# A change to a kernel

A Trainium2 kernel in raw Bass. Each change is traced through the code before it is run; then its result is given, and at the end why.

## The kernel

This version passes the check below.

~~~python
from contextlib import ExitStack
import concourse.bass as bass
from concourse import mybir
F32 = mybir.dt.float32
F32R = mybir.dt.float32r
I32 = mybir.dt.int32
ALU = mybir.AluOpType
ACT = mybir.ActivationFunctionType
P = 128
NF = 27
D = 128
B = 512
TILES = B // P
SLOTS = 32
QUADS = P // 4
ROWS = NF // 2
PAIRS = ROWS * NF
TP = 125
ROWS_1250 = (6, 12, 13, 14, 15, 19, 23, 24, 25)
ONEHOT = [0, 1, 2, 5, 8, 16, 18, 20, 21, 26, 25, 24]
CHUNKS = [10 if f in ROWS_1250 else 8 for f in ONEHOT]
CHUNKS_MAX = max(CHUNKS)
BASE = [sum(CHUNKS[:o]) for o in range(len(ONEHOT) + 1)]
GATHERED = [f for f in range(NF) if f not in ONEHOT]
SLOT_FEATURE = GATHERED + ONEHOT
NG, NO = len(GATHERED), len(ONEHOT)
HALVED = 2
GROUPS = (NG + 3) // 4
ONEHOT_CHUNKS = 12
SPLIT = 3
RAW = 7
RAW_CHUNKS = BASE[RAW]
RAW_AT = [BASE[o] % RAW_CHUNKS for o in range(NO)]
WARM_START = [2, 1]
SPREAD = 3
IDS_RING = 5
ROW_TILES = 3
FILLS = 4
FILL_QUADS = QUADS // FILLS
BANK_QUADS = QUADS // 2
BESIDE_LOOKUP = {4: "turn.0.0 turn.0.1", 6: "turn.0.2 turn.0.3", 9: "turn.1.0 turn.1.1"}
AFTER_LOOKUPS = """
dots.0.0 turn.1.2 dots.0.1 turn.1.3 dots.0.2 turn.2.0 dots.0.3 spread.0
turn.2.1 dots.1.0 lower.0 upper.0 turn.2.2 dots.1.1 fold.0 layer1.0 dots.1.2 more1.0 relu1.0 dots.1.3 spread.1
layer2.0 turn.2.3 lower.1 upper.1 more2.0 dots.2.0 fold.1 layer1.1 dots.2.1 more1.1 relu1.1 dots.2.2 layer2.1
dots.2.3 spread.2 more2.1 turn.3.0 turn.3.1 lower.2 upper.2 turn.3.2 fold.2 turn.3.3 layer1.2
dots.3.0 more1.2 relu1.2 dots.3.1 layer2.2 dots.3.2 more2.2 dots.3.3 spread.3 warm.6 lower.3 upper.3
fold.3 layer1.3 more1.3 relu1.3 layer2.3 more2.3
"""
def step(text):
    name, *at = text.split(".")
    return (name, *(int(a) for a in at))
def step_order():
    order = []
    for o in range(NO):
        order.append(("lookup", o))
        order += [step(text) for text in BESIDE_LOOKUP.get(o, "").split()]
    return order + [step(text) for text in AFTER_LOOKUPS.split()]
def group_slots(g):
    return range(4 * g, min(4 * g + 4, NG))
def table_parts(o):
    half = CHUNKS[o] // 2
    return [slice(0, half), slice(half, CHUNKS[o])] if o < HALVED else [slice(0, CHUNKS[o])]
def load_parts(o):
    return table_parts(o) if o == 0 else [slice(0, CHUNKS[o])]
def parts_through(o):
    return sum(len(table_parts(n)) for n in range(o + 1))
def fold_order():
    order = []
    for r in range(ROWS):
        for c in range(NF):
            order.append((14 + r, c) if c < 14 + r else (c - 13, r))
    return order
def dlrm_tower(nc, ids_pt, ids_oh, tables, tables_oh, dense_t, w1, b1, w2, b2, w3, out):
    N1, N2 = w1.shape[1], w2.shape[1]
    K1 = w1.shape[0]
    KT = (K1 + P - 1) // P
    KL = K1 - (KT - 1) * P
    ZL = PAIRS - (KT - 1) * P
    M1 = N1 // P
    with ExitStack() as ctx:
        def sb(name, shape, dt=F32):
            return ctx.enter_context(nc.sbuf_tensor(name, shape, dt))
        def ps(name, shape):
            return ctx.enter_context(nc.psum_tensor(name, shape, F32))
        def sem(name):
            return ctx.enter_context(nc.semaphore(name))
        ident = sb("ident", [P, P])
        fold_mask = sb("fold_mask", [P, ROWS, ROWS], I32)
        first_row = sb("first_row", [P, 2])
        select = sb("select", [SPREAD, SPREAD], F32R)
        ids_sb = sb("ids_sb", [P, TILES * NF], I32)
        ids_row = sb("ids_row", [SPREAD, B], I32)
        ids_flat = sb("ids_flat", [SPREAD, B], F32R)
        ids_all = sb("ids_all", [P, IDS_RING, B], I32)
        ids_rel = sb("ids_rel", [P, 2, B])
        rows = sb("rows", [P, ROW_TILES, NG, D])
        table = sb("table", [P, RAW_CHUNKS, D])
        table_hi = sb("table_hi", [P, SPLIT, CHUNKS_MAX, D], F32R)
        table_lo = sb("table_lo", [P, SPLIT, CHUNKS_MAX, D], F32R)
        onehot = sb("onehot", [P, ONEHOT_CHUNKS, B], F32R)
        emb_t = sb("emb_t", [P, TILES, QUADS, 4, NF])
        dots_t = sb("dots_t", [P, NF, SLOTS])
        fold = sb("fold", [P, ROWS, NF])
        feat_t = sb("feat_t", [P, KT, B])
        w1_sb = sb("w1_sb", [P, KT, N1])
        w2_sb = sb("w2_sb", [P, M1, N2])
        w3_sb = sb("w3_sb", [P, N2])
        b1_sb = sb("b1_sb", [P, M1])
        b2_sb = sb("b2_sb", [P, N2])
        h1 = sb("h1", [P, M1, P])
        h2 = sb("h2", [P, N2])
        h2_w3 = sb("h2_w3", [P, N2])
        y_sb = sb("y_sb", [P, TILES])
        emb_ps = ps("emb_ps", [P, 2, 512])
        dots_ps = ps("dots_ps", [P, 4, 512])
        layer_ps = [ps("layer_v_ps", [P, 512]), ps("layer_s_ps", [P, 512])]
        ids_in = sem("ids_in")
        ids_row_in = sem("ids_row_in")
        ids_cast = sem("ids_cast")
        ids_spread = sem("ids_spread")
        table_in = [[sem(f"table{o}_{part}_in") for part in range(len(load_parts(o)))] for o in range(NO)]
        ids_all_in = [sem(f"ids_all{o}_in") for o in range(SPREAD, NO)]
        ids_shifted = sem("ids_shifted")
        weights_in = sem("weights_in")
        hi_made = sem("hi_made")
        lo_made = sem("lo_made")
        rows_in = [[sem(f"rows{t}_{g}_in") for g in range(GROUPS)] for t in range(TILES)]
        consts_set = sem("consts_set")
        consts_made = sem("consts_made")
        mask_set = sem("mask_set")
        mask_made = sem("mask_made")
        onehot_made = sem("onehot_made")
        onehot_used = sem("onehot_used")
        lookup_copied = sem("lookup_copied")
        turned = sem("turned")
        turn_copied = sem("turn_copied")
        dots_filled = sem("dots_filled")
        dots_turned = sem("dots_turned")
        fold_base = sem("fold_base")
        fold_made = sem("fold_made")
        fold_copied = sem("fold_copied")
        last_fold_copied = sem("last_fold_copied")
        h1_summed = sem("h1_summed")
        h1_done_v = sem("h1_done_v")
        h1_done_s = sem("h1_done_s")
        h2_summed = sem("h2_summed")
        h2_biased = sem("h2_biased")
        y_done = sem("y_done")
        y_out = sem("y_out")
        order = step_order()
        emb_steps = [s for s in order if s[0] in ("turn", "fold")]
        emb_use = {step: n for n, step in enumerate(emb_steps)}
        def table_rows(o, chunks):
            return table[0:TP, RAW_AT[o] + chunks.start:RAW_AT[o] + chunks.stop, :]
        def hi_rows(o, chunks):
            return table_hi[0:TP, o % SPLIT, chunks, :]
        def lo_rows(o, chunks):
            return table_lo[0:TP, o % SPLIT, chunks, :]
        def lookup_ps(o):
            return dots_ps[:, o % 4, :]
        def fold_ps(t, k):
            n = emb_use["fold", t]
            if t == TILES - 1 and k == KT - 1:
                return emb_ps[:, (n + 1) % 2, 0:P]
            return emb_ps[:, n % 2, k * P:(k + 1) * P]
        def fold_ps_full(t):
            return emb_ps[:, emb_use["fold", t] % 2, 0:(KT - 1) * P].rearrange("p (k b) -> p k b", b=P)
        def h1_ps(t, n):
            if t == TILES - 1:
                return dots_ps[:, n, 0:P]
            return layer_ps[n % 2][:, n // 2 * P:(n // 2 + 1) * P]
        def h1_order(t):
            return list(range(M1)) if t == TILES - 1 else [*range(0, M1, 2), *range(1, M1, 2)]
        def h1_ready(t, n):
            own = h1_order(t).index(n if t == TILES - 1 else M1 - 2 + n % 2)
            return t * M1 + own + 1
        def dots_bank(t, i):
            return dots_ps[:, t % 2 * 2 + i // BANK_QUADS, :]
        def dots_rows(t, rows_of):
            return (dots_ps[:, t % 2 * 2:t % 2 * 2 + 2, 0:BANK_QUADS * NF]
                    .rearrange("p k (q g) -> p g k q", g=NF)[:, rows_of, :, :])
        def ids_ps(o):
            return layer_ps[o % 2]
        def h2_ps(t):
            return layer_ps[1][:, 2 * P:2 * P + N2]
        block = ctx.enter_context(nc.Block())
        def load_table(sp, o):
            for part, chunks in enumerate(load_parts(o)):
                sp.dma_start(table[:, RAW_AT[o] + chunks.start:RAW_AT[o] + chunks.stop, :],
                             tables_oh[o][:, chunks, :]).then_inc(table_in[o][part], 16)
        def load_ids(sp, o):
            if o >= SPREAD + IDS_RING:
                sp.wait_ge(ids_shifted, o - IDS_RING + 1)
            sp.dma_start(ids_all[:, (o - SPREAD) % IDS_RING, :],
                         ids_oh[o * B:(o + 1) * B].partition_broadcast(P)).then_inc(ids_all_in[o - SPREAD], 16)
        def load_weights(sp):
            sp.dma_start(w1_sb[:, 0:KT - 1, :],
                         w1[0:(KT - 1) * P, :].rearrange("(k p) n -> p k n", p=P)).then_inc(weights_in, 16)
            sp.dma_start(w1_sb[0:KL, KT - 1, :], w1[(KT - 1) * P:K1, :]).then_inc(weights_in, 16)
            sp.dma_start(w2_sb[:, :, :], w2.rearrange("(k p) n -> p k n", p=P)).then_inc(weights_in, 16)
            sp.dma_start(feat_t[ZL:KL, KT - 1, :], dense_t).then_inc(weights_in, 16)
            sp.dma_start(w3_sb[:, :], w3.partition_broadcast(P)).then_inc(weights_in, 16)
            sp.dma_start(b1_sb[:, :], b1).then_inc(weights_in, 16)
            sp.dma_start(b2_sb[:, :], b2.partition_broadcast(P)).then_inc(weights_in, 16)
        @block.sync
        def _(sp):
            sp.dma_start(ids_row[:, :],
                         ids_oh[0:SPREAD * B].rearrange("(o b) -> o b", b=B)).then_inc(ids_row_in, 16)
            for o in range(NO):
                if o >= SPREAD:
                    load_ids(sp, o)
                if o >= RAW:
                    sp.wait_ge(lo_made, parts_through(o - RAW + 1))
                load_table(sp, o)
            load_weights(sp)
            for t in range(TILES):
                sp.wait_ge(y_done, t + 1)
                sp.dma_start(out[t * P:(t + 1) * P, :], y_sb[:, t:t + 1]).then_inc(y_out, 16)
            sp.wait_ge(y_out, 16 * TILES)
        @block.gpsimd
        def _(pool):
            nc.gpsimd.memset(ident[:, :], 0.0).then_inc(consts_set, 1)
            nc.gpsimd.iota(first_row[:, 0:1], [[0, 1]], base=0, channel_multiplier=-8,
                           allow_small_or_imprecise_dtypes=True).then_inc(consts_made, 1)
            nc.gpsimd.iota(first_row[:, 1:2], [[0, 1]], base=0, channel_multiplier=-10,
                           allow_small_or_imprecise_dtypes=True).then_inc(consts_made, 1)
            pool.wait_ge(consts_set, 1)
            nc.gpsimd.affine_select(out=ident[:, :], in_=ident[:, :], compare_op=ALU.not_equal, fill=1.0,
                                    base=0, pattern=[[-1, P]], channel_multiplier=1).then_inc(consts_made, 1)
            nc.gpsimd.memset(fold_mask[:, :, :], 1).then_inc(mask_set, 1)
            pool.wait_ge(ids_in, 16)
            for t in range(TILES):
                if t == 1:
                    pool.wait_ge(mask_set, 1)
                    nc.gpsimd.affine_select(out=fold_mask[:, :, :], in_=fold_mask[:, :, :], compare_op=ALU.is_ge,
                                            fill=0.0, base=0, pattern=[[-1, ROWS], [1, ROWS]],
                                            channel_multiplier=0).then_inc(mask_made, 1)
                if t >= ROW_TILES:
                    pool.wait_ge(turned, emb_use["turn", t - ROW_TILES, GROUPS - 1] + 1)
                for g in range(GROUPS):
                    for slot in group_slots(g):
                        at = t * NF + SLOT_FEATURE[slot]
                        nc.gpsimd.indirect_dma_start(
                            rows[:, t % ROW_TILES, slot, :], None, tables[SLOT_FEATURE[slot]],
                            bass.IndirectOffsetOnAxis(ap=ids_sb[:, at:at + 1], axis=0)).then_inc(rows_in[t][g], 16)
        @block.tensor
        def _(pe):
            def warm_up(count):
                for _ in range(count):
                    nc.tensor.matmul(dots_ps[:, 0, 0:P], ident[:, :], ident[:, :], start=True, stop=True)
            def spread_ids(o):
                if o == 0:
                    pe.wait_ge(ids_cast, 2)
                if o >= 2:
                    pe.wait_ge(ids_shifted, o - 1)
                nc.tensor.matmul(ids_ps(o)[0:TP, :], select[:, o:o + 1].broadcast_to((SPREAD, TP)), ids_flat[:, :],
                                 start=True, stop=True).then_inc(ids_spread, 1)
            def lookup(o):
                if o >= 4:
                    pe.wait_ge(lookup_copied, o - 3)
                bank = lookup_ps(o)
                steps = [(half, part, c) for half in table_parts(o) for part in ("hi", "lo")
                         for c in range(half.start, half.stop)]
                if o >= HALVED:
                    steps = [(half, part, c) for half in table_parts(o)
                             for c in range(half.start, half.stop) for part in ("hi", "lo")]
                for n, (half, part, c) in enumerate(steps):
                    if c == half.start:
                        pe.wait_ge(hi_made if part == "hi" else lo_made,
                                   parts_through(o - 1) + table_parts(o).index(half) + 1)
                    if part == "hi":
                        pe.wait_ge(onehot_made, BASE[o] + c + 1)
                        rows_c = hi_rows(o, c)
                    else:
                        rows_c = lo_rows(o, c)
                    mm = nc.tensor.matmul(bank, rows_c, onehot[0:TP, (BASE[o] + c) % ONEHOT_CHUNKS, :],
                                          start=(n == 0), stop=(n == len(steps) - 1))
                    if part == "lo":
                        mm.then_inc(onehot_used, 1)
            def wait_copied(n):
                name, t = emb_steps[n][0:2]
                if name == "fold":
                    pe.wait_ge(fold_copied, t + 1)
                else:
                    pe.wait_ge(turn_copied, sum(s[0] == "turn" for s in emb_steps[0:n + 1]))
            def turn(t, g):
                n = emb_use["turn", t, g]
                if n >= 2:
                    wait_copied(n - 2)
                bank = emb_ps[:, n % 2, :]
                pe.wait_ge(rows_in[t][g], 16 * len(group_slots(g)))
                for i, slot in enumerate(group_slots(g)):
                    mm = nc.tensor.transpose(bank[:, i * P:(i + 1) * P],
                                             rows[:, t % ROW_TILES, slot, :], ident[:, :])
                mm.then_inc(turned, 1)
            def dots_fill(t, fill):
                if fill == 0:
                    pe.wait_ge(lookup_copied, NO)
                    wait_copied(emb_use["turn", t, GROUPS - 1])
                    if t >= 2:
                        pe.wait_ge(dots_turned, 2 * (t - 1))
                for i in range(fill * FILL_QUADS, (fill + 1) * FILL_QUADS):
                    at = i % BANK_QUADS * NF
                    for j in range(4):
                        mm = nc.tensor.matmul(dots_bank(t, i)[32 * j:32 * j + NF, at:at + NF],
                                              emb_t[:, t, i, j, :], emb_t[:, t, i, j, :],
                                              start=True, stop=True)
                mm.then_inc(dots_filled, 1)
            def turn_fold(t):
                pairs = fold[:, :, :].rearrange("p r c -> p (r c)")
                pe.wait_ge(fold_made, t + 1)
                n = emb_use["fold", t]
                wait_copied(n - 2)
                if t == TILES - 1:
                    wait_copied(n - 1)
                for k in range(KT):
                    m = min(P, PAIRS - k * P)
                    mm = nc.tensor.transpose(fold_ps(t, k)[0:m, :], pairs[:, k * P:k * P + m], ident[:, :])
                mm.then_inc(turned, 1)
            def layer1(t, half):
                if t == 0:
                    pe.wait_ge(weights_in, 16 * 7)
                if t < TILES - 1:
                    pe.wait_ge(fold_copied, t + 1)
                else:
                    pe.wait_ge(last_fold_copied, 1)
                if 1 <= t < TILES - 1 and half == 1:
                    pe.wait_ge(h2_biased, t)
                ks = [KT - 1, *range(KT - 1)]
                for n in h1_order(t)[half * M1 // 2:(half + 1) * M1 // 2]:
                    for k in ks:
                        if t == TILES - 1 and n == 0 and k < KT - 1:
                            pe.wait_ge(fold_copied, t + k + 1)
                        rows_k = P if k < KT - 1 else KL
                        mm = nc.tensor.matmul(h1_ps(t, n), w1_sb[0:rows_k, k, n * P:(n + 1) * P],
                                              feat_t[0:rows_k, k, t * P:(t + 1) * P],
                                              start=(k == ks[0]), stop=(k == ks[-1]))
                    mm.then_inc(h1_summed, 1)
            def layer2(t, half):
                if t == TILES - 1 and half == 0:
                    pe.wait_ge(h2_biased, t)
                if t < TILES - 1:
                    pe.wait_ge(h1_done_v, (t + 1) * M1 // 2)
                    pe.wait_ge(h1_done_s, (t + 1) * M1 // 2)
                ks = h1_order(t)
                for k in ks[half * M1 // 2:(half + 1) * M1 // 2]:
                    if t == TILES - 1:
                        pe.wait_ge((h1_done_v, h1_done_s)[k % 2], t * M1 // 2 + k // 2 + 1)
                    mm = nc.tensor.matmul(h2_ps(t), h1[:, k, :], w2_sb[:, k, :],
                                          start=(k == ks[0]), stop=(k == ks[-1]))
                if half == 1:
                    mm.then_inc(h2_summed, 1)
            pe.wait_ge(consts_made, 3)
            warm_up(WARM_START[0])
            spread_ids(0)
            spread_ids(1)
            warm_up(WARM_START[1])
            for step, *at in order:
                if step == "lookup":
                    if at[0] + 2 < SPREAD:
                        spread_ids(at[0] + 2)
                    lookup(*at)
                elif step == "turn":
                    turn(*at)
                elif step == "dots":
                    dots_fill(*at)
                elif step == "fold":
                    turn_fold(*at)
                elif step == "layer1":
                    layer1(*at, 0)
                elif step == "more1":
                    layer1(*at, 1)
                elif step == "layer2":
                    layer2(*at, 0)
                elif step == "more2":
                    layer2(*at, 1)
                elif step == "warm":
                    warm_up(*at)
        @block.scalar
        def _(act):
            act.dma_start(ids_sb[:, :], ids_pt).then_inc(ids_in, 16)
            def split_table(o):
                if o >= SPLIT:
                    act.wait_ge(onehot_used, BASE[o - SPLIT + 1])
                for part, chunks in enumerate(table_parts(o)):
                    act.wait_ge(table_in[o][min(part, len(load_parts(o)) - 1)], 16)
                    nc.scalar.copy(hi_rows(o, chunks), table_rows(o, chunks)).then_inc(hi_made, 1)
            def shift_ids(o):
                if o < SPREAD:
                    act.wait_ge(ids_spread, o + 1)
                    ids = ids_ps(o)
                else:
                    act.wait_ge(ids_all_in[o - SPREAD], 16)
                    ids = ids_all[:, (o - SPREAD) % IDS_RING, :]
                if o == 0:
                    act.wait_ge(consts_made, 3)
                if o >= 2:
                    act.wait_ge(onehot_made, BASE[o - 1])
                kind = (CHUNKS[o] == 10) * 1
                nc.scalar.activation(ids_rel[0:TP, o % 2, :], ids[0:TP, :], ACT.Identity,
                                     bias=first_row[0:TP, kind:kind + 1]).then_inc(ids_shifted, 1)
            def copy_lookup(o):
                act.wait_ge(onehot_used, BASE[o + 1])
                nc.scalar.copy(emb_t[:, :, :, :, NG + o].rearrange("d t i j -> d t j i"),
                               lookup_ps(o).rearrange("d (t j i) -> d t j i", j=4, i=QUADS)
                               ).then_inc(lookup_copied, 1)
            def copy_turned(t, g):
                use, n = emb_use["turn", t, g], len(group_slots(g))
                act.wait_ge(turned, use + 1)
                nc.scalar.copy(emb_t[:, t, :, :, 4 * g:4 * g + n].rearrange("d i j s -> d j i s"),
                               emb_ps[:, use % 2, 0:n * P].rearrange("d (s j i) -> d j i s", s=n, j=4)
                               ).then_inc(turn_copied, 1)
            def lower(t):
                act.wait_ge(dots_turned, 2 * t + 1)
                if t >= 1:
                    act.wait_ge(turned, emb_use["fold", t - 1] + 1)
                nc.scalar.copy(fold[:, :, :], dots_t[:, NF - ROWS:NF, 0:NF]).then_inc(fold_base, 1)
            def copy_last_fold(t):
                act.wait_ge(turned, emb_use["fold", t] + 1)
                nc.scalar.copy(feat_t[0:ZL, KT - 1, t * P:(t + 1) * P],
                               fold_ps(t, KT - 1)[0:ZL, :]).then_inc(last_fold_copied, 1)
            def layer1(t):
                if t == 0:
                    act.wait_ge(weights_in, 16 * 7)
                else:
                    act.wait_ge(h2_summed, t)
                for n in range(1, M1, 2):
                    act.wait_ge(h1_summed, h1_ready(t, n))
                    nc.scalar.activation(h1[:, n, :], h1_ps(t, n), ACT.Relu,
                                         bias=b1_sb[:, n:n + 1]).then_inc(h1_done_s, 1)
            for o in range(SPLIT):
                if o < 2:
                    shift_ids(o)
                split_table(o)
            for step, *at in order:
                if step == "lookup":
                    if at[0] + 2 < NO:
                        shift_ids(at[0] + 2)
                    copy_lookup(*at)
                    if at[0] + SPLIT < NO:
                        split_table(at[0] + SPLIT)
                elif step == "turn":
                    copy_turned(*at)
                elif step == "lower":
                    lower(*at)
                elif step == "fold" and at[0] == TILES - 1:
                    copy_last_fold(*at)
                elif step == "relu1":
                    layer1(*at)
        @block.vector
        def _(dve):
            dve.wait_ge(consts_made, 3)
            nc.vector.tensor_copy(select[:, :], ident[0:SPREAD, 0:SPREAD]).then_inc(ids_cast, 1)
            dve.wait_ge(ids_row_in, 16)
            nc.vector.tensor_copy(ids_flat[:, :], ids_row[:, :]).then_inc(ids_cast, 1)
            def lower_part(o, part):
                chunks = table_parts(o)[part]
                dve.wait_ge(hi_made, parts_through(o - 1) + part + 1)
                nc.vector.tensor_tensor(lo_rows(o, chunks), table_rows(o, chunks),
                                        hi_rows(o, chunks).bitcast(F32), ALU.subtract).then_inc(lo_made, 1)
            def make_onehot(o, chunks):
                dve.wait_ge(ids_shifted, o + 1)
                for c in range(chunks.start, chunks.stop):
                    n = BASE[o] + c
                    if n >= ONEHOT_CHUNKS:
                        dve.wait_ge(onehot_used, n - ONEHOT_CHUNKS + 1)
                    nc.vector.tensor_single_scalar(onehot[0:TP, n % ONEHOT_CHUNKS, :], ids_rel[0:TP, o % 2, :],
                                                   float(c), op=ALU.is_equal).then_inc(onehot_made, 1)
            def spread(t):
                dve.wait_ge(dots_filled, (t + 1) * FILLS)
                if t >= 1:
                    dve.wait_ge(fold_base, t)
                    dve.wait_ge(fold_made, t)
                for rows_of in (slice(NF - ROWS, NF), slice(0, ROWS)):
                    nc.vector.transpose(dots_t[:, rows_of, :].rearrange("p g (k q) -> p g k q", k=2),
                                        dots_rows(t, rows_of)).then_inc(dots_turned, 1)
            def upper(t):
                dve.wait_ge(dots_turned, 2 * t + 2)
                dve.wait_ge(fold_base, t + 1)
                if t == 0:
                    dve.wait_ge(mask_made, 1)
                nc.vector.copy_predicated(fold[:, :, 14:NF], fold_mask[:, :, :],
                                          dots_t[:, 0:ROWS, 1:1 + ROWS]).then_inc(fold_made, 1)
            def copy_fold(t):
                cols = slice(t * P, (t + 1) * P)
                dve.wait_ge(turned, emb_use["fold", t] + 1)
                if t < TILES - 1:
                    nc.vector.tensor_copy(feat_t[:, 0:KT - 1, cols], fold_ps_full(t))
                    nc.vector.tensor_copy(feat_t[0:ZL, KT - 1, cols],
                                          fold_ps(t, KT - 1)[0:ZL, :]).then_inc(fold_copied, 1)
                else:
                    for k in range(KT - 1):
                        nc.vector.tensor_copy(feat_t[:, k, cols], fold_ps(t, k)).then_inc(fold_copied, 1)
            def layer1(t):
                if t == 0:
                    dve.wait_ge(weights_in, 16 * 7)
                else:
                    dve.wait_ge(h2_summed, t)
                for n in range(0, M1, 2):
                    dve.wait_ge(h1_summed, h1_ready(t, n))
                    nc.vector.tensor_scalar(h1[:, n, :], h1_ps(t, n), b1_sb[:, n:n + 1], 0.0,
                                            ALU.add, ALU.max).then_inc(h1_done_v, 1)
            def layer2(t):
                dve.wait_ge(h2_summed, t + 1)
                nc.vector.tensor_tensor(h2[:, :], h2_ps(t), b2_sb[:, :], ALU.add).then_inc(h2_biased, 1)
                dve.wait_ge(h2_biased, t + 1)
                nc.vector.scalar_tensor_tensor(h2_w3[:, :], h2[:, :], 0.0, w3_sb[:, :], ALU.max, ALU.mult,
                                               accum_out=y_sb[:, t:t + 1]).then_inc(y_done, 1)
            for step, *at in order:
                if step == "lookup":
                    o = at[0]
                    for part, chunks in enumerate(table_parts(o)):
                        if o < HALVED:
                            make_onehot(o, chunks)
                            lower_part(o, part)
                        else:
                            lower_part(o, part)
                            make_onehot(o, chunks)
                elif step == "spread":
                    spread(*at)
                elif step == "upper":
                    upper(*at)
                elif step == "fold":
                    copy_fold(*at)
                elif step == "layer1":
                    layer1(*at)
                elif step == "more2":
                    layer2(*at)
def kernel(**inputs):
    import numpy as np
    import concourse.bacc as bacc
    from concourse.bass_utils import run_bass_kernel_spmd as run
    nc = bacc.Bacc("TRN2", target_bir_lowering=False, num_devices=1)
    arrays = {}
    def given(name, a):
        a = np.ascontiguousarray(a)
        arrays["in_" + name] = a
        return nc.dram_tensor("in_" + name, a.shape, mybir.dt.from_np(a.dtype), kind="ExternalInput").ap()
    ids = np.asarray(inputs["ids"])
    w1 = np.asarray(inputs["W_top1"])
    pair = []
    for a, b in fold_order():
        hi, lo = max(SLOT_FEATURE[a], SLOT_FEATURE[b]), min(SLOT_FEATURE[a], SLOT_FEATURE[b])
        pair.append(hi * (hi - 1) // 2 + lo)
    order = pair + list(range(PAIRS, w1.shape[0]))
    args = [
        given("ids_pt", ids.reshape(TILES, P, NF).transpose(1, 0, 2).reshape(P, TILES * NF)),
        given("ids_oh", ids.T[ONEHOT].reshape(NO * B)),
        [None if f in ONEHOT else given(f"tbl_{f}", inputs[f"tbl_{f}"]) for f in range(NF)],
        [given(f"tbl_{f}", np.concatenate([np.asarray(inputs[f"tbl_{f}"]).reshape(TP, n, D),
                                           np.zeros((P - TP, n, D), np.float32)]))
         for f, n in zip(ONEHOT, CHUNKS)],
        given("dense_t", np.asarray(inputs["dense_ctx"]).T),
        given("w1", w1[order]),
        given("b1", np.asarray(inputs["b_top1"]).reshape(-1, P).T),
        given("w2", inputs["W_top2"]),
        given("b2", inputs["b_top2"]),
        given("w3", np.asarray(inputs["W_top3"]).reshape(-1)),
    ]
    out = nc.dram_tensor("out_y", (B, 1), F32, kind="ExternalOutput").ap()
    dlrm_tower(nc, *args, out)
    r = run(nc, [arrays], core_ids=[0])
    return r.results[0]["out_y"]
~~~

## The check

Each version is built for the chip and then run in the instruction-level simulator with its race detector on. The run must end, and the outputs must be finite and agree with the reference within bounds. A version can fail by a data race, a semaphore race, a deadlock, NaN or inf, wrong values, a read of memory that it has not written, or a refusal by the build. The simulator fills memory that was never written with NaN and refuses most reads of bytes that still belong to an earlier tile.

## Change 1, to the kernel above

~~~diff
--- before.py
+++ after.py
@@ -40,12 +40,12 @@
 BANK_QUADS = QUADS // 2
 BESIDE_LOOKUP = {4: "turn.0.0 turn.0.1", 6: "turn.0.2 turn.0.3", 9: "turn.1.0 turn.1.1"}
 AFTER_LOOKUPS = """
-dots.0.0 turn.1.2 dots.0.1 turn.1.3 dots.0.2 turn.2.0 dots.0.3 spread.0
-turn.2.1 dots.1.0 lower.0 upper.0 turn.2.2 dots.1.1 fold.0 layer1.0 dots.1.2 more1.0 relu1.0 dots.1.3 spread.1
-layer2.0 turn.2.3 lower.1 upper.1 more2.0 dots.2.0 fold.1 layer1.1 dots.2.1 more1.1 relu1.1 dots.2.2 layer2.1
-dots.2.3 spread.2 more2.1 turn.3.0 turn.3.1 lower.2 upper.2 turn.3.2 fold.2 turn.3.3 layer1.2
-dots.3.0 more1.2 relu1.2 dots.3.1 layer2.2 dots.3.2 more2.2 dots.3.3 spread.3 warm.6 lower.3 upper.3
-fold.3 layer1.3 more1.3 relu1.3 layer2.3 more2.3
+dots.0.0 turn.1.2 dots.0.1 turn.1.3 dots.0.2 dots.0.3 spread.0
+dots.1.0 turn.2.0 dots.1.1 lower.0 upper.0 fold.0 layer1.0 dots.1.2 more1.0 relu1.0 dots.1.3 spread.1
+layer2.0 more2.0 turn.2.1 turn.2.2 lower.1 upper.1 fold.1 layer1.1 turn.2.3 more1.1 relu1.1 dots.2.0 dots.2.1 layer2.1
+dots.2.2 more2.1 dots.2.3 spread.2 turn.3.0 turn.3.1 lower.2 upper.2 warm.2 fold.2 layer1.2 turn.3.2 more1.2 relu1.2
+layer2.2 turn.3.3 more2.2 dots.3.0 dots.3.1 dots.3.2 dots.3.3 spread.3 sums.2 warm.6 lower.3 upper.3
+fold.3 layer1.3 more1.3 relu1.3 layer2.3 more2.3 layer3.3
 """
 def step(text):
     name, *at = text.split(".")
@@ -71,13 +71,13 @@
         for c in range(NF):
             order.append((14 + r, c) if c < 14 + r else (c - 13, r))
     return order
-def dlrm_tower(nc, ids_pt, ids_oh, tables, tables_oh, dense_t, w1, b1, w2, b2, w3, out):
+def dlrm_tower(nc, ids_pt, ids_oh, tables, tables_oh, dense_t, w1, b1, w2, b2, w3, b2_by_p, w3_by_p, out):
     N1, N2 = w1.shape[1], w2.shape[1]
     K1 = w1.shape[0]
     KT = (K1 + P - 1) // P
     KL = K1 - (KT - 1) * P
     ZL = PAIRS - (KT - 1) * P
-    M1 = N1 // P
+    M1, M2 = N1 // P, N2 // P
     with ExitStack() as ctx:
         def sb(name, shape, dt=F32):
             return ctx.enter_context(nc.sbuf_tensor(name, shape, dt))
@@ -106,12 +106,17 @@
         w1_sb = sb("w1_sb", [P, KT, N1])
         w2_sb = sb("w2_sb", [P, M1, N2])
         w3_sb = sb("w3_sb", [P, N2])
+        w3_col = sb("w3_col", [P, M2])
+        b2_col = sb("b2_col", [P, M2])
         b1_sb = sb("b1_sb", [P, M1])
         b2_sb = sb("b2_sb", [P, N2])
         h1 = sb("h1", [P, M1, P])
         h2 = sb("h2", [P, N2])
         h2_w3 = sb("h2_w3", [P, N2])
-        y_sb = sb("y_sb", [P, TILES])
+        h2_last = sb("h2_last", [P, M2, P])
+        y_by_p = sb("y_by_p", [P, TILES - 1])
+        y_sb = sb("y_sb", [TILES - 1, P])
+        y_last = sb("y_last", [1, P])
         emb_ps = ps("emb_ps", [P, 2, 512])
         dots_ps = ps("dots_ps", [P, 4, 512])
         layer_ps = [ps("layer_v_ps", [P, 512]), ps("layer_s_ps", [P, 512])]
@@ -147,6 +152,12 @@
         h2_summed = sem("h2_summed")
         h2_biased = sem("h2_biased")
         y_done = sem("y_done")
+        y_turned = sem("y_turned")
+        y_copied = sem("y_copied")
+        h2_done_v = sem("h2_done_v")
+        h2_done_s = sem("h2_done_s")
+        y_summed = sem("y_summed")
+        y_last_copied = sem("y_last_copied")
         y_out = sem("y_out")
         order = step_order()
         emb_steps = [s for s in order if s[0] in ("turn", "fold")]
@@ -184,6 +195,8 @@
             return layer_ps[o % 2]
         def h2_ps(t):
             return layer_ps[1][:, 2 * P:2 * P + N2]
+        y_ps = layer_ps[0][0:TILES - 1, 2 * P:3 * P]
+        y_last_ps = layer_ps[0][0:1, 0:P]
         block = ctx.enter_context(nc.Block())
         def load_table(sp, o):
             for part, chunks in enumerate(load_parts(o)):
@@ -201,6 +214,8 @@
             sp.dma_start(w2_sb[:, :, :], w2.rearrange("(k p) n -> p k n", p=P)).then_inc(weights_in, 16)
             sp.dma_start(feat_t[ZL:KL, KT - 1, :], dense_t).then_inc(weights_in, 16)
             sp.dma_start(w3_sb[:, :], w3.partition_broadcast(P)).then_inc(weights_in, 16)
+            sp.dma_start(w3_col[:, :], w3_by_p).then_inc(weights_in, 16)
+            sp.dma_start(b2_col[:, :], b2_by_p).then_inc(weights_in, 16)
             sp.dma_start(b1_sb[:, :], b1).then_inc(weights_in, 16)
             sp.dma_start(b2_sb[:, :], b2.partition_broadcast(P)).then_inc(weights_in, 16)
         @block.sync
@@ -214,10 +229,13 @@
                     sp.wait_ge(lo_made, parts_through(o - RAW + 1))
                 load_table(sp, o)
             load_weights(sp)
-            for t in range(TILES):
-                sp.wait_ge(y_done, t + 1)
-                sp.dma_start(out[t * P:(t + 1) * P, :], y_sb[:, t:t + 1]).then_inc(y_out, 16)
-            sp.wait_ge(y_out, 16 * TILES)
+            sp.wait_ge(y_copied, 1)
+            sp.dma_start(out[0:(TILES - 1) * P, :].rearrange("(t p) o -> t (p o)", p=P),
+                         y_sb[:, :]).then_inc(y_out, 16)
+            sp.wait_ge(y_last_copied, 1)
+            sp.dma_start(out[(TILES - 1) * P:TILES * P, :].rearrange("p o -> o p"),
+                         y_last[:, :]).then_inc(y_out, 16)
+            sp.wait_ge(y_out, 32)
         @block.gpsimd
         def _(pool):
             nc.gpsimd.memset(ident[:, :], 0.0).then_inc(consts_set, 1)
@@ -320,7 +338,7 @@
                 mm.then_inc(turned, 1)
             def layer1(t, half):
                 if t == 0:
-                    pe.wait_ge(weights_in, 16 * 7)
+                    pe.wait_ge(weights_in, 16 * 9)
                 if t < TILES - 1:
                     pe.wait_ge(fold_copied, t + 1)
                 else:
@@ -338,19 +356,34 @@
                                               start=(k == ks[0]), stop=(k == ks[-1]))
                     mm.then_inc(h1_summed, 1)
             def layer2(t, half):
-                if t == TILES - 1 and half == 0:
-                    pe.wait_ge(h2_biased, t)
-                if t < TILES - 1:
-                    pe.wait_ge(h1_done_v, (t + 1) * M1 // 2)
-                    pe.wait_ge(h1_done_s, (t + 1) * M1 // 2)
+                pe.wait_ge(h1_done_v, (t + 1) * M1 // 2)
+                pe.wait_ge(h1_done_s, (t + 1) * M1 // 2)
                 ks = h1_order(t)
                 for k in ks[half * M1 // 2:(half + 1) * M1 // 2]:
-                    if t == TILES - 1:
-                        pe.wait_ge((h1_done_v, h1_done_s)[k % 2], t * M1 // 2 + k // 2 + 1)
                     mm = nc.tensor.matmul(h2_ps(t), h1[:, k, :], w2_sb[:, k, :],
                                           start=(k == ks[0]), stop=(k == ks[-1]))
                 if half == 1:
                     mm.then_inc(h2_summed, 1)
+            def layer2_last(n):
+                t = TILES - 1
+                if n == 0:
+                    pe.wait_ge(h2_biased, t)
+                    pe.wait_ge(y_copied, 1)
+                for k in range(M1):
+                    if n == 0:
+                        pe.wait_ge((h1_done_v, h1_done_s)[k % 2], t * M1 // 2 + k // 2 + 1)
+                    mm = nc.tensor.matmul(layer_ps[n][:, 0:P], w2_sb[:, k, n * P:(n + 1) * P],
+                                          h1[:, k, :], start=(k == 0), stop=(k == M1 - 1))
+                mm.then_inc(h2_summed, 1)
+            def layer3_last():
+                for k in range(M2):
+                    pe.wait_ge((h2_done_v, h2_done_s)[k], 1)
+                    mm = nc.tensor.matmul(y_last_ps, w3_col[:, k:k + 1], h2_last[:, k, :],
+                                          start=(k == 0), stop=(k == M2 - 1))
+                mm.then_inc(y_summed, 1)
+            def turn_sums():
+                pe.wait_ge(y_done, TILES - 1)
+                nc.tensor.matmul(y_ps, y_by_p[:, :], ident[:, :], start=True, stop=True).then_inc(y_turned, 1)
             pe.wait_ge(consts_made, 3)
             warm_up(WARM_START[0])
             spread_ids(0)
@@ -371,10 +404,16 @@
                     layer1(*at, 0)
                 elif step == "more1":
                     layer1(*at, 1)
-                elif step == "layer2":
-                    layer2(*at, 0)
-                elif step == "more2":
-                    layer2(*at, 1)
+                elif step in ("layer2", "more2"):
+                    half = int(step == "more2")
+                    if at[0] < TILES - 1:
+                        layer2(*at, half)
+                    else:
+                        layer2_last(half)
+                elif step == "layer3":
+                    layer3_last()
+                elif step == "sums":
+                    turn_sums()
                 elif step == "warm":
                     warm_up(*at)
         @block.scalar
@@ -422,13 +461,23 @@
                                fold_ps(t, KT - 1)[0:ZL, :]).then_inc(last_fold_copied, 1)
             def layer1(t):
                 if t == 0:
-                    act.wait_ge(weights_in, 16 * 7)
+                    act.wait_ge(weights_in, 16 * 9)
                 else:
                     act.wait_ge(h2_summed, t)
                 for n in range(1, M1, 2):
                     act.wait_ge(h1_summed, h1_ready(t, n))
                     nc.scalar.activation(h1[:, n, :], h1_ps(t, n), ACT.Relu,
                                          bias=b1_sb[:, n:n + 1]).then_inc(h1_done_s, 1)
+            def copy_sums():
+                act.wait_ge(y_turned, 1)
+                nc.scalar.copy(y_sb[:, :], y_ps).then_inc(y_copied, 1)
+            def layer2_last():
+                act.wait_ge(h2_summed, TILES - 1 + 2)
+                nc.scalar.activation(h2_last[:, 1, :], layer_ps[1][:, 0:P], ACT.Relu,
+                                     bias=b2_col[:, 1:2]).then_inc(h2_done_s, 1)
+            def layer3_last():
+                act.wait_ge(y_summed, 1)
+                nc.scalar.copy(y_last[:, :], y_last_ps).then_inc(y_last_copied, 1)
             for o in range(SPLIT):
                 if o < 2:
                     shift_ids(o)
@@ -448,6 +497,12 @@
                     copy_last_fold(*at)
                 elif step == "relu1":
                     layer1(*at)
+                elif step == "sums":
+                    copy_sums()
+                elif step == "more2" and at[0] == TILES - 1:
+                    layer2_last()
+                elif step == "layer3":
+                    layer3_last()
         @block.vector
         def _(dve):
             dve.wait_ge(consts_made, 3)
@@ -494,7 +549,7 @@
                         nc.vector.tensor_copy(feat_t[:, k, cols], fold_ps(t, k)).then_inc(fold_copied, 1)
             def layer1(t):
                 if t == 0:
-                    dve.wait_ge(weights_in, 16 * 7)
+                    dve.wait_ge(weights_in, 16 * 9)
                 else:
                     dve.wait_ge(h2_summed, t)
                 for n in range(0, M1, 2):
@@ -506,7 +561,11 @@
                 nc.vector.tensor_tensor(h2[:, :], h2_ps(t), b2_sb[:, :], ALU.add).then_inc(h2_biased, 1)
                 dve.wait_ge(h2_biased, t + 1)
                 nc.vector.scalar_tensor_tensor(h2_w3[:, :], h2[:, :], 0.0, w3_sb[:, :], ALU.max, ALU.mult,
-                                               accum_out=y_sb[:, t:t + 1]).then_inc(y_done, 1)
+                                               accum_out=y_by_p[:, t:t + 1]).then_inc(y_done, 1)
+            def layer2_last():
+                dve.wait_ge(h2_summed, TILES - 1 + 1)
+                nc.vector.tensor_scalar(h2_last[:, 0, :], layer_ps[0][:, 0:P], b2_col[:, 0:1], 0.0,
+                                        ALU.add, ALU.max).then_inc(h2_done_v, 1)
             for step, *at in order:
                 if step == "lookup":
                     o = at[0]
@@ -525,8 +584,10 @@
                     copy_fold(*at)
                 elif step == "layer1":
                     layer1(*at)
-                elif step == "more2":
+                elif step == "more2" and at[0] < TILES - 1:
                     layer2(*at)
+                elif step == "layer2" and at[0] == TILES - 1:
+                    layer2_last()
 def kernel(**inputs):
     import numpy as np
     import concourse.bacc as bacc
@@ -557,6 +618,8 @@
         given("w2", inputs["W_top2"]),
         given("b2", inputs["b_top2"]),
         given("w3", np.asarray(inputs["W_top3"]).reshape(-1)),
+        given("b2_by_p", np.asarray(inputs["b_top2"]).reshape(-1, P).T),
+        given("w3_by_p", np.asarray(inputs["W_top3"]).reshape(-1, P).T),
     ]
     out = nc.dram_tensor("out_y", (B, 1), F32, kind="ExternalOutput").ap()
     dlrm_tower(nc, *args, out)
~~~

### Trace

1. The diff, in order.
- `AFTER_LOOKUPS`: turns, dots and layer steps move; `warm.2` (into `dots_ps` bank 0), `sums.2` and `layer3.3` are new. The parity of `emb_use` shifts.
- Signature: `b2_by_p`, `w3_by_p`, `M2`.
- Buffers: `w3_col`, `b2_col`, `h2_last`, `y_by_p`, `y_last`; `y_sb` becomes [3, 128].
- Semaphores: `y_turned`, `y_copied`, `h2_done_v`, `h2_done_s`, `y_summed`, `y_last_copied`.
- PSUM views: `y_ps` (`layer_ps[0]`, columns 256:384) and `y_last_ps` (`layer_ps[0]`, columns 0:128).
- sync: two more weight DMAs, two output DMAs.
- tensor: `layer2` loses its last-tile waits; `layer2_last`, `layer3_last`, `turn_sums` are added.
- scalar and vector: matching helpers and dispatch; the weight count becomes 9.
- Host: two more inputs.

2. Space. M1 is 4 and M2 is 2: four `dots_ps` banks take `h1_ps` for the last tile, and `(h2_done_v, h2_done_s)[k]` has two entries. RAW_CHUNKS is 56, KT is 3. Bytes per partition before: 512+676+8+12+432+2048+2048+10240+4096+23040+28672+15360+15360+24576+55296+3456+1404+6144+6144+4096+1024+16+1024+2048+1024+1024+16 = 209796. Added: 1024+8+8+12+512+512-16 = 2060, giving 211856. Padding each odd size to 32 bytes adds 176, giving 212032. The Trainium skill's SBUF page puts the usable size near 208 KiB, 212992. It fits.

3. The emb ring. New uses: turn.0.0 to turn.1.3 are 0 to 7, turn.2.0 is 8, fold.0 is 9, turn.2.1 and 2.2 are 10 and 11, fold.1 is 12, turn.2.3 is 13, turn.3.0 and 3.1 are 14 and 15, fold.2 is 16, turn.3.2 and 3.3 are 17 and 18, fold.3 is 19. Does each use wait for the reader of two uses before? `wait_copied(n - 2)` is computed from the list: use 11 waits on `fold_copied` 1, use 14 on `fold_copied` 2, use 18 on `fold_copied` 3. Fold.3 also waits on use 18, because it borrows the other bank. The ring follows the new order.

4. Cycles among the queues. PE at fold.0 needs `fold_made` 1, from `upper(0)`, which needs `fold_base` 1, from ACT's `lower(0)` after the copy of turn.2.0; PE issued turn.2.0 and dots.0.3 before. PE at layer2.0 needs both `h1_done` counts at 2: DVE does layer1.0 before spread.1, and ACT does relu1.0 once more1.0 has finished. PE at more1.1 needs `h2_biased` 1, which DVE makes at more2.0, before `upper.1`. PE at more1.2 needs 2, made at more2.1. PE at sums.2 needs `y_done` 3, which DVE makes at more2.2, before spread.3. ACT reaches `copy_sums` after the copy of turn.3.3. No cycle appears.

5. dots banks across tiles. `dots_bank` gives tiles 0 and 2 banks 0 and 1, tiles 1 and 3 banks 2 and 3. dots.2.0 waits `dots_turned` 2, dots.3.0 waits 4. Turn.2.3 comes before dots.2.0 and turn.3.3 before dots.3.0, so the `wait_copied` of each fill 0 refers to an earlier step. Ordered.

6. `warm.2`. `warm_up` has no wait of its own:
`nc.tensor.matmul(dots_ps[:, 0, 0:P], ident[:, :], ident[:, :], start=True, stop=True)`.
It writes bank 0, columns 0 to 127, on all 128 partitions. In the old order only `warm.6` ran late, after fold.2 had waited on `fold_made` 3. Now the list reads `dots.2.3 spread.2 turn.3.0 turn.3.1 lower.2 upper.2 warm.2 fold.2`. On PE this is dots.2.3, turn.3.0, turn.3.1, two warm matmuls, then fold.2, since spread, lower and upper are not PE steps.
Who reads bank 0 then? DVE's `spread(2)` transposes `dots_rows(2, ...)`: `t % 2 * 2` is 0, so banks 0 and 1, columns 0 to 16 * 27 - 1 = 431. The write falls inside that read.

7. Does any PE wait before `warm.2` imply that spread.2 is done, that is `dots_turned` 6?
- dots.2.0: `dots_turned` 2, which is tile 0.
- layer2.1 and more2.1: `h1_done_v` and `h1_done_s` at 4, from tile 1's relus; DVE's part precedes spread.2.
- turn.3.0: use 12, `fold_copied` 2, made by DVE before spread.2; and `rows_in[3][0]`, whose gathers wait only on `turned` 4.
- turn.3.1: use 13, ACT's copy of turn.2.3, already waited on by dots.2.0; and `rows_in[3][1]`.
None reaches spread.2. The first PE wait that does is in `turn_fold(2)`, `pe.wait_ge(fold_made, t + 1)` with 3, and it stands after `warm.2`.
spread.2 itself can start only at `dots_filled` 12, raised by dots.2.3. PE then has only eight transposes to issue before the warm matmuls, and nothing makes it wait for the two DVE transposes. The read and the overwrite are unordered: the identity product may replace the first 128 columns of tile 2's dots before they are read. The PSUM page adds that TensorE writing and VectorE reading one bank and quadrant together is a collision, with no arbitration.

8. `warm.6`, the other late one: fold.2 has passed with `fold_made` 3 by then, and tile 3 uses banks 2 and 3. Ordered.

9. `turn_sums`. `y_by_p` columns 0 to 2 are complete at `y_done` 3. Stationary [128, 3] and moving [128, 128] give [3, 128] at layer_v columns 256:384. The previous layer_v readers, DVE's tile 2 relus, are closed by `h1_done_v` in layer2.2. ACT copies to `y_sb` and raises `y_copied`, on which SP waits.

10. `layer2_last`. Half 0 waits `h2_biased` 3 and `y_copied` 1, then writes `layer_ps[0]` 0:128; half 1 writes `layer_ps[1]` 0:128. ACT's tile 2 reads of layer_v's sister bank were closed by `h1_done_s` in layer2.2, DVE's read of `h2_ps(2)` by `h2_biased` 3. `h2_summed` goes 4, 5; DVE waits 4, ACT 5. `h1_done` is waited on per k. `layer3_last` overwrites `layer_ps[0]` only after `h2_done_v`. Ordered.

11. Weights and output. Nine DMAs raise `weights_in` to 144, matching `16 * 9` on all three engines. The bias operands are [128, 1]. The two stores total 32, as waited. Closed.

12. Weighing. The build should accept the version, and the new last-tile path is ordered. `warm.2` writes a bank that DVE is still to read, with no wait between, on every schedule; wrong values may follow, but the race detector should meet the unordered pair first. The forecast is a data race on `dots_ps` bank 0 between `warm.2` and spread.2.

Verdict before the run: it fails with a data race (chance of passing: 4 in 100).

### Result

The version failed with a data race.

~~~text
PsumBankConflict: PSUM bank conflict (core 0): DVE READ(dots_ps) and the earlier PE WRITE(dots_ps) both use PSUM bank 2, partitions 0-31, and nothing orders them: the earlier instruction is PE instruction #682 and engine DVE is only synchronized with PE instructions through #673.
Prior Instruction I-1166 :  PE Matmult out=[dt.float32@dots_ps_set:[[2048, 128], [1, 128]]] in=[dt.float32@ident_set:[[128, 128], [1, 128]], dt.float32@ident_set:[[128, 128], [1, 128]]] start_tensor_calc=True stop_tensor_calc=True tile_size=(128, 128) tile_position=(0, 0) 
Current Instruction I-1834 : DVE StreamTranspose wait:S[fold_made]>=2 out=[dt.float32@dots_t_set+448:[[864, 128], [1, 416]]] in=[dt.float32@dots_ps_set+14:[[2048, 128], [1, 13], [512, 2], [27, 16]]]  update:S[dots_turned]++1
~~~

## Trying a fix

Steps 6 and 7 found this: PE #682 is a `warm.2` matmul, and the DVE transpose waiting on `fold_made` 2 is spread.2's first. PSUM bank 2 is `dots_ps` bank 0, behind `emb_ps`. The warm matmuls need an idle bank: tile 1's bank 2, closed by `fold_made` 2.

~~~diff
--- before.py
+++ after.py
@@ -44,5 +44,5 @@
 dots.1.0 turn.2.0 dots.1.1 lower.0 upper.0 fold.0 layer1.0 dots.1.2 more1.0 relu1.0 dots.1.3 spread.1
 layer2.0 more2.0 turn.2.1 turn.2.2 lower.1 upper.1 fold.1 layer1.1 turn.2.3 more1.1 relu1.1 dots.2.0 dots.2.1 layer2.1
-dots.2.2 more2.1 dots.2.3 spread.2 turn.3.0 turn.3.1 lower.2 upper.2 warm.2 fold.2 layer1.2 turn.3.2 more1.2 relu1.2
+dots.2.2 more2.1 dots.2.3 spread.2 turn.3.0 turn.3.1 lower.2 upper.2 warm.2.2 fold.2 layer1.2 turn.3.2 more1.2 relu1.2
 layer2.2 turn.3.3 more2.2 dots.3.0 dots.3.1 dots.3.2 dots.3.3 spread.3 sums.2 warm.6 lower.3 upper.3
 fold.3 layer1.3 more1.3 relu1.3 layer2.3 more2.3 layer3.3
@@ -265,7 +265,7 @@
         @block.tensor
         def _(pe):
-            def warm_up(count):
+            def warm_up(count, bank=0):
                 for _ in range(count):
-                    nc.tensor.matmul(dots_ps[:, 0, 0:P], ident[:, :], ident[:, :], start=True, stop=True)
+                    nc.tensor.matmul(dots_ps[:, bank, 0:P], ident[:, :], ident[:, :], start=True, stop=True)
             def spread_ids(o):
                 if o == 0:
~~~

Before `warm.2.2`, PE has passed fold.1 with `fold_made` 2, which DVE raises after both transposes of spread.1, so bank 2 has no reader left. dots.3.0 rewrites the bank later in PE order, and spread.3 waits for that. `warm.6` keeps bank 0, after fold.2's wait on `fold_made` 3. No count, semaphore or space changes. The remaining risk is a second fault in the new last-tile path or its stores, which the first one hid. Chance of passing: 90 in 100.

The patched version passed the check.

The run confirms that no unordered pair is left in the simulator and that no second fault lay behind the first; the patched version was not run on a chip. The patch cures the fault. It adds no wait, keeps the warm matmuls in their place and gives up no overlap. Bank 3 of `dots_ps` would serve as well, since spread.1 read both banks, or the step could stand after fold.2.

## Why change 1 failed

The deciding rule is that a PE write over PSUM data that another engine still has to read must be ordered after that read, by a wait that comes before the write and implies that the read is done, directly or through other engines. The PSUM page adds that the two engines must not be in one bank and quadrant at once, whichever columns they use. Before the change no filler matmul stood between dots.2.3 and fold.2, and `warm.6` ran behind `fold_made` 3.

A chip would be exposed too: the page says a matmul racing a VectorE read raises `PSUM_COLLISION`, and the warm product can overwrite unread dots (not run).

The trace in hindsight. Steps 6 and 7 decided it. One wording in step 7 is false: the tile 3 gathers "wait only on `turned` 4". The pool queue also waits on `ids_in` 16 before the gather loop, and on `consts_set` 1 and `mask_set` 1 before tile 3. None of these reaches spread.2, so the finding stands.

Step 2 took M1 as 4, M2 as 2 and KT as 3 from how the code uses them, since the weight shapes are not printed. The patched version changes only the bank of the two warm matmuls and passed, so the findings of steps 2 to 5 and 8 to 11, that nothing else fails, hold in the simulator.

To carry over. When a filler matmul that writes a shared PSUM bank is moved or added, find every read on another engine of what the bank then holds, and check that a wait earlier on the PE queue implies that those reads are done. The wait need not be on the reader's own semaphore: here `fold_made` 2, raised by `upper(1)`, covers the transposes of spread.1.
